# A change to a kernel

A Trainium2 kernel in raw Bass. Each change is traced through the code before it is run; then its result is given, and at the end why.

## The inputs

From the reference program:

~~~python
kernel_name = 'mk_decoder_postln_d2_seqx_r8_3d9e60'
~~~

The reference program's inputs, by name, type and shape:

~~~text
x: float32 [4, 256, 256]
ctx_2048: float32 [4, 256, 256]
L0_attn_Wq: float32 [256, 2048]
L0_attn_Wk: float32 [256, 2048]
L0_attn_Wv: float32 [256, 2048]
L0_attn_Wo: float32 [2048, 256]
L0_xattn_decay: float32 [1, 16, 1]
L0_ffn_norm_w: float32 [256]
L0_ffn_gate_w: float32 [32, 256]
L0_ffn_w13: float32 [32, 256, 256]
L0_ffn_w2: float32 [32, 128, 256]
L0_ffn_shared_gate_w: float32 [256, 128]
L0_ffn_shared_up_w: float32 [256, 128]
L0_ffn_shared_down_w: float32 [128, 256]
L1_attn_w_q: float32 [256, 2048]
L1_attn_w_kv: float32 [256, 1024]
L1_attn_w_dense: float32 [2048, 256]
L1_xattn_Wi: float32 [768, 16]
L1_xattn_bi: float32 [16]
L1_xattn_Wf: float32 [768, 16]
L1_xattn_bf: float32 [16]
L1_xattn_ln_scale: float32 [256]
L1_ffn_gate_weight: float32 [64, 256]
L1_ffn_inv_mapping: int32 [8, 8]
L1_ffn_mask_up_W: float32 [8, 256, 8]
L1_ffn_gate_W: float32 [8, 176, 256]
L1_ffn_gate_qa: float32 [8, 8, 8, 256]
L1_ffn_gate_qb: float32 [8, 8, 176, 8]
L1_ffn_gate_scale: float32 [8, 176]
L1_ffn_up_W: float32 [8, 176, 256]
L1_ffn_up_qa: float32 [8, 8, 8, 256]
L1_ffn_up_qb: float32 [8, 8, 176, 8]
L1_ffn_up_scale: float32 [8, 176]
L1_ffn_down_W: float32 [8, 256, 176]
L1_ffn_down_qa: float32 [8, 8, 8, 176]
L1_ffn_down_qb: float32 [8, 8, 256, 8]
L1_ffn_down_scale: float32 [8, 256]
L1_ffn_sh_gate_W: float32 [352, 256]
L1_ffn_sh_up_W: float32 [352, 256]
L1_ffn_sh_down_W: float32 [256, 352]
~~~

## The kernel

This version passes the check below. Parts that the changes do not touch are left out, as marked.

~~~python
from contextlib import ExitStack
import concourse.bass as bass
from concourse import mybir
import numpy as np
P = 128
B, S, D = 4, 256, 256
T = B * S
NT = T // P
DC = D // P
QT = S // P
HALF = T // 2
H, HD = 16, 128
# ... lines 13 to 22 left out
AX = mybir.AxisListType.X
# ... lines 24 to 33 left out
    def sb(self, name, shape, dt=F32):
        return self.stack.enter_context(self.nc.sbuf_tensor(name, shape, dt))
    def at(self, name, shape, address, dt=F32):
        return self.nc.alloc_sbuf_tensor_at(name, shape, dt, offset=address)
    def ps(self, name, shape, dt=F32):
        return self.stack.enter_context(self.nc.psum_tensor(name, shape, dt))
    def sem(self, name):
        if not self.sems:
            self.stack.callback(self.clear)
        self.sems.append(self.nc.alloc_semaphore(name=name))
        return self.sems[-1]
# ... lines 45 to 50 left out
        for sem in self.sems:
# ... lines 52 to 57 left out
    for _ in range(times):
# ... lines 59 to 246 left out
class MaskedAttend(Attend):
# ... lines 248 to 264 left out
    def maxima(self, dve, n, b):
# ... lines 266 to 268 left out
        for i, cells in enumerate((slice(0, P), slice(P, P + S))):
            done = dve.tensor_tensor_reduce(self.probs[:, b, cells], self.score_ps[:, r, cells], self.k.mask_bf[:, cells],
                                            -1.0, 3e38, ALU.add, ALU.min, self.nmax[:, b, i:i + 1])
        done.then_inc(self.maxed, 1)
# ... lines 273 to 278 left out
def layer0_attention(nc, k, I):
    with ExitStack() as stack:
# ... lines 281 to 291 left out
        at = MaskedAttend(m, k, "a0", k.y)
        squared = m.sem("a0_squared")
        x_high, x_low = m.sem("a0_x_high"), m.sem("a0_x_low")
# ... lines 295 to 312 left out
        with nc.Block() as block:
            @block.sync
            def _(sp):
# ... lines 316 to 331 left out
                rows = SLOTS // P // ZERO_DMAS
                for h in range(3, H):
# ... lines 334 to 337 left out
                    if i < ZERO_DMAS:
                        sp.dma_start(k.slots[i * P * rows:(i + 1) * P * rows, :].rearrange("(p r) d -> p (r d)", p=P),
                                     k.zeros[:, None, :].to_broadcast([P, rows * D // k.zeros.shape[1],
                                                                       k.zeros.shape[1]])).then_inc(k.zeroed, 16)
            @block.tensor
            def _(pe):
                def project(h, pair, par, c):
# ... lines 345 to 352 left out
                    if h == 0:
                        pe.wait_ge(x_low, DC * (half + 1))
# ... lines 355 to 366 left out
                    else:
                        tokens = slice(half * HALF, (half + 1) * HALF)
# ... lines 369 to 403 left out
            def _(dve):
# ... lines 405 to 416 left out
                dve.memset(k.zeros[:, :], 0.0).then_inc(k.zeros_ready, 1)
                dve.memset(k.minus_half[:, :], -0.5)
                for half in range(2):
                    tokens = slice(half * HALF, (half + 1) * HALF)
                    for kc in range(DC):
                        dve.wait_ge(x_high, DC * half + kc + 1)
                        dve.tensor_tensor(x_l[:, kc, tokens], k.xT[:, kc, tokens], x_h[:, kc, tokens], ALU.subtract
                                          ).then_inc(x_low, 1)
# ... lines 425 to 490 left out
            def _(act):
# ... lines 492 to 502 left out
                for half in range(2):
                    tokens = slice(half * HALF, (half + 1) * HALF)
                    act.wait_ge(k.x_in[half], 16 * DC)
                    for kc in range(DC):
                        act.activation(x_h[:, kc, tokens], k.xT[:, kc, tokens], ACT.Copy).then_inc(x_high, 1)
# ... lines 508 to 532 left out
SLOTS = E0 * CAP
ZERO_DMAS = 4
# ... lines 535 to 816 left out
def layer0_experts(nc, k, I):
    RING = 4
    with ExitStack() as stack:
        m = Memory(nc, stack)
        rows = m.sb("e_rows", [P, RING, 2, D])
# ... lines 822 to 884 left out
            def _(pool):
                def cut_low(e, r):
                    pool.wait_ge(w_high, e + 1)
                    pool.tensor_tensor(w13_p.l[:, r], w13[:, r], w13_p.h[:, r], ALU.subtract).then_inc(w_low, 1)
                with pool.Fori(0, E0 // RING) as rnd:
                    for r in range(RING):
                        cut_low(RING * rnd + r, r)
# ... lines 892 to 939 left out
            def _(act):
                def keep_rows(e, r):
                    act.wait_ge(turned, e + 1)
                    at_least(act, up_done, e - 1)
                    act.activation(rowsT.h[:, r % 2, :], turn_ps[:, r % 2, :], ACT.Copy).then_inc(rowsT_high, 1)
                def cut_high(e, r, rnd):
                    act.wait_ge(w_in[r], 16 * (rnd + 1))
                    at_least(act, up_done, e - RING + 1)
                    act.activation(w13_p.h[:, r], w13[:, r], ACT.Copy).then_inc(w_high, 1)
                cut_high(0, 0, 0)
                keep_rows(0, 0)
                cut_high(1, 1, 0)
                def emit(rnd, first, last):
                    for r in range(RING):
                        e = RING * rnd + r
                        if not (last and r == RING - 1):
                            keep_rows(e + 1, (r + 1) % RING)
                        if not (last and r >= RING - 2):
                            cut_high(e + 2, (r + 2) % RING, rnd + (r >= RING - 2))
                        act.wait_ge(up_done, e + 1)
                        at_least(act, act_done, e - 1)
                        act.activation(silu[:, r % 2, :], up_ps[:, r % 2, 0:CAP], ACT.Silu).then_inc(silu_done, 1)
                rounds(act, emit, beside=layer1_prefetch)
            @block.vector
            def _(dve):
                def keep_out(e, r, rnd):
                    dve.wait_ge(down_done, e + 1)
                    at_least(dve, stored[r], 16 * rnd)
                    dve.tensor_copy(out[:, r, :, :].rearrange("p s d -> p (s d)"), down_ps[:, r % 2, :]
                                    ).then_inc(out_kept, 1)
                def rows_low(e, r):
                    dve.wait_ge(rowsT_high, e + 1)
                    dve.tensor_tensor(rowsT.l[:, r % 2, :], turn_ps[:, r % 2, :], rowsT.h[:, r % 2, :], ALU.subtract
                                      ).then_inc(rowsT_low, 1)
                rows_low(0, 0)
                def emit(rnd, first, last):
                    for r in range(RING):
                        e = RING * rnd + r
                        if not (last and r == RING - 1):
                            rows_low(e + 1, (r + 1) % RING)
                        dve.wait_ge(silu_done, e + 1)
                        at_least(dve, down_done, e - 1)
                        dve.tensor_tensor(actT[:, r % 2, :], silu[:, r % 2, :], up_ps[:, r % 2, CAP:2 * CAP], ALU.mult
                                          ).then_inc(act_done, 1)
                        if not (first and r == 0):
                            keep_out(e - 1, (r - 1) % RING, rnd - (r == 0))
                rounds(dve, emit, peeled=2)
                keep_out(E0 - 1, RING - 1, E0 // RING - 1)
def norm_tail(block, k, ln, turn_ps, turned, extra_pe=None, pe_after=None, act_after=None, act_first=None):
# ... lines 989 to 991 left out
    def _(act):
        if act_first:
            act_first(act)
        for t in range(NT + LAG + 1):
            if t < NT:
                ln.squares(act, t)
            u = t - LAG - 1
            if u >= 0:
                act.wait_ge(turned, u + 1)
                act.activation(k.xT[:, :, u * P:(u + 1) * P],
                               turn_ps[:, u % 2, 0:D].rearrange("p (c s) -> p c s", c=DC), ACT.Copy
                               ).then_inc(k.xT_ready, 1)
                if act_after and u:
                    act_after(act, u - 1)
        if act_after:
            act_after(act, NT - 1)
    @block.tensor
    def _(pe):
        if extra_pe:
            extra_pe(pe)
        for t in range(NT):
            pe.wait_ge(ln.normed, t + 1)
            if t >= 2:
                pe.wait_ge(k.xT_ready, base + t - 1)
            for c in range(DC):
                last = pe.transpose(turn_ps[:, t % 2, c * P:(c + 1) * P], k.x[:, t, c * P:(c + 1) * P], k.ident[:, :])
            last.then_inc(turned, 1)
            if pe_after and t:
                pe.wait_ge(k.xT_ready, base + t)
                pe_after(pe, t - 1)
        if pe_after:
            pe.wait_ge(k.xT_ready, base + NT)
            pe_after(pe, NT - 1)
# ... lines 1025 to 1035 left out
def layer1_attention(nc, k, I):
    UNITS = B * H
    STEPS = 2 * H
    with ExitStack() as stack:
# ... lines 1040 to 1042 left out
        w_p, x_p = Parts(m, "a1_w", [P, 2, DC, HD]), k.c_p
# ... lines 1044 to 1046 left out
        at = MaskedAttend(m, k, "a1", k.h)
        fetched = k.fetched
        part = m.sem("a1_part")
        w_in = [m.sem("a1_w_in0"), m.sem("a1_w_in1")]
        w_high, w_low = m.sem("a1_w_high"), m.sem("a1_w_low")
        x_low = m.sem("a1_x_low")
# ... lines 1053 to 1055 left out
        EARLY = 4
        first = [("x", 0), ("v", 0), ("x", 1), ("v", 1), ("kb", (0, 0)), ("qb", (0, 0)), ("qb", (1, 0)),
# ... lines 1058 to 1072 left out
        def got(t, j):
            row = TOP0 * t + j
# ... lines 1075 to 1082 left out
        with nc.Block() as block:
            @block.sync
            def _(sp):
                for step in range(STEPS):
                    at_least(sp, w_low, step - 1)
                    head = step % H
                    sp.dma_start(w[:, step % 2], I["L1_attn_w_q"][:, head * HD:(head + 1) * HD
                                                                  ].rearrange("(c p) d -> p c d", p=P)
                                 ).then_inc(w_in[step % 2], 16)
                    if step == 6:
                        layer1_loads(sp, k, I)
                    if step == 20:
                        sp.wait_ge(job_kept, number["k", 7] + 1)
                        sp.dma_start(k.spread_w, I["spread"]).then_inc(k.spread_in, 16)
                sp.wait_ge(at.turned, UNITS)
                sp.dma_start(k.c_tok[:, :, :], I["ctx_2048"].rearrange("b (t p) d -> p (b t) d", p=P)
                             ).then_inc(k.ctx1_in, 16)
# ... lines 1100 to 1137 left out
            def _(pe):
                def job(kind, which):
# ... lines 1140 to 1160 left out
                    elif kind == "qb":
                        step, b = which
                        pe.wait_ge(w_low, step + 1)
                        pe.wait_ge(x_low, 2 * b + 2)
# ... lines 1165 to 1173 left out
                    else:
                        half = which // H
                        pe.wait_ge(w_low, which + 1)
                        pe.wait_ge(x_low, 4 * half + 4)
# ... lines 1178 to 1205 left out
            def _(dve):
                parts = [0]
                def add(t):
                    dve.wait_ge(fetched[t], TOP0 * 16)
                    for j in range(TOP0 - 1):
                        dve.scalar_tensor_tensor(k.y[:, t, :], got(t, j), k.weight[:, t, j:j + 1], k.y[:, t, :],
                                                 ALU.mult, ALU.add).then_inc(part, 1)
                        parts[0] += 1
                        dve.wait_ge(part, parts[0])
# ... lines 1215 to 1221 left out
                def low(t):
                    cells = slice(t * P, (t + 1) * P)
                    dve.wait_ge(job_kept, number["x", t] + 1)
                    dve.tensor_tensor(x_p.l[:, :, cells], k.xT[:, :, cells], x_p.h[:, :, cells], ALU.subtract
                                      ).then_inc(x_low, 1)
# ... lines 1227 to 1260 left out
            def _(act):
                def keep(kind, which):
# ... lines 1263 to 1265 left out
                    if kind == "x":
# ... lines 1267 to 1269 left out
                        done = act.activation(x_p.h[:, :, cells], both, ACT.Copy)
                    elif kind == "v":
                        done = act.activation(v[:, which, :], from_, ACT.Copy)
                    elif kind == "kb":
                        g, b = which
                        done = act.activation(kT[:, g, b * S:(b + 1) * S], from_[:, 0:S], ACT.Copy)
                    elif kind == "qb":
                        step, b = which
                        done = act.activation(q[:, 2 * b + step, :], from_[:, 0:S], ACT.Copy, scale=HD ** -0.5)
                    elif kind == "k":
                        half, g = divmod(which, GROUPS)
                        done = act.activation(kT[:, g, half * HALF:(half + 1) * HALF], from_, ACT.Copy)
                    else:
                        r = 2 * (which % 2)
                        done = act.activation(q[:, r:r + 2, :].rearrange("p t d -> p (t d)"), from_, ACT.Copy,
                                              scale=HD ** -0.5)
                    done.then_inc(job_kept, 1)
# ... lines 1287 to 1320 left out
def layer1_project(nc, k, I):
# ... lines 1322 to 1324 left out
    with ExitStack() as stack:
# ... lines 1326 to 1332 left out
        rounded = m.at("p1_rounded", [P, H, T], k.ctxT_at, F32R)
        projected = m.sem("p1_projected")
        c_high, c_low = m.sem("p1_c_high"), m.sem("p1_c_low")
# ... lines 1336 to 1340 left out
        def tokens(t):
            return slice(t * P, (t + 1) * P)
        def heads_w(i):
            return slice(i * HEADS_W, (i + 1) * HEADS_W)
        def heads_c(i):
            return slice(i * HEADS_C, (i + 1) * HEADS_C)
        def high_of(t, heads):
            return first_h[:, heads, :] if t == 1 else rounded[:, heads, tokens(t - 2)]
        def low_of(t, heads):
            return rounded[:, heads, tokens(t)]
        with nc.Block() as block:
            @block.tensor
            def _(pe):
                def turn(t):
                    pe.wait_ge(ln.normed, t + 1)
                    if t >= 2:
                        pe.wait_ge(k.xT_ready, base + t - 1)
                    for c in range(DC):
                        last = pe.transpose(turn_ps[:, t % 2, c * P:(c + 1) * P], k.x[:, t, c * P:(c + 1) * P],
                                            k.ident[:, :])
                    last.then_inc(turned, 1)
                pe.wait_ge(k.wo1_in, 16)
                for h in range(H):
                    last = pe.matmul(y_ps[:, 0, 0:D], k.ctxT[:, h, tokens(0)], k.wo[:, h, :], start=h == 0,
                                     stop=h == H - 1)
                last.then_inc(projected, 1)
                for t in range(1, NT):
                    at_least(pe, ln.summed, t - 1)
                    for h in range(H):
                        if h % HEADS_C == 0:
                            pe.wait_ge(low, CUTS * (t - 1) + h // HEADS_C + 1)
                        if t == 1 and h % HEADS_W == 0:
                            pe.wait_ge(wo_low, h // HEADS_W + 1)
                        last = product(pe, y_ps[:, t % 2, 0:D], (high_of(t, h), low_of(t, h)),
                                       (wo_h[:, h, :], wo_l[:, h, :]), h == 0, h == H - 1)
                    last.then_inc(projected, 1)
                    turn(t - 1)
                turn(NT - 1)
            @block.vector
            def _(dve):
                def cut_low(t, i):
                    dve.wait_ge(high, CUTS * (t - 1) + i + 1)
                    dve.tensor_tensor(low_of(t, heads_c(i)), k.ctxT[:, heads_c(i), tokens(t)], high_of(t, heads_c(i)),
                                      ALU.subtract).then_inc(low, 1)
                for what, i in CUT_ORDER:
                    if what == "c":
                        cut_low(1, i)
                        continue
                    dve.wait_ge(wo_high, i + 1)
                    dve.tensor_tensor(wo_l[:, heads_w(i), :], k.wo[:, heads_w(i), :], wo_h[:, heads_w(i), :],
                                      ALU.subtract).then_inc(wo_low, 1)
                for t in range(NT):
                    dve.wait_ge(projected, t + 1)
                    dve.scalar_tensor_tensor(ln.t[:, t, :], y_ps[:, t % 2, 0:D], 1.0, k.x[:, t, :], ALU.mult,
                                             ALU.add, accum_out=ln.sum[:, t:t + 1]).then_inc(ln.summed, 1)
                    ln.mean(dve, t)
                    if t + 2 < NT:
                        cut_low(t + 2, 0)
                    ln.apply(dve, t)
                    if t + 2 < NT:
                        cut_low(t + 2, 1)
                    if t in (2, 4):
# ... lines 1403 to 1408 stand in the diff
                    ln.power(pool, t)
            @block.scalar
            def _(act):
                def cut_high(t, i):
                    if t >= 2:
                        act.wait_ge(projected, t - 1)
                    act.activation(high_of(t, heads_c(i)), k.ctxT[:, heads_c(i), tokens(t)], ACT.Copy).then_inc(high, 1)
                def keep_turned(t):
                    act.wait_ge(turned, t + 1)
                    act.activation(k.xT[:, :, tokens(t)], turn_ps[:, t % 2, 0:D].rearrange("p (c s) -> p c s", c=DC),
                                   ACT.Copy).then_inc(k.xT_ready, 1)
                act.wait_ge(k.wo1_in, 16)
                for what, i in CUT_ORDER:
                    if what == "c":
                        cut_high(1, i)
                    else:
                        act.activation(wo_h[:, heads_w(i), :], k.wo[:, heads_w(i), :], ACT.Copy).then_inc(wo_high, 1)
                for t in range(NT):
                    if t + 2 < NT:
                        cut_high(t + 2, 0)
                    ln.squares(act, t)
                    if t + 2 < NT:
# ... lines 1431 to 1437 stand in the diff
                        act.activation(k.c_p.h[:, t // 2, :], k.cT[:, t // 2, :], ACT.Copy).then_inc(c_high, 1)
                    if t:
# ... lines 1440 to 1445 stand in the diff
ROWS = P // B
GROUP = P // VW
# ... lines 1448 to 1455 stand in the diff
        i_ps, f_ps = m.ps("g_i_ps", [P, 512]), m.ps("g_f_ps", [P, 512])
        turn_ps = m.ps("g_turn_ps", [P, 512])
        f, mag, e, ln1, logf, F, g, M, mm, nm, least = (m.sb(f"g_{n}", [P, S]) for n in
                                                        ("f", "mag", "e", "ln1", "logf", "F", "g", "M", "m", "nm",
                                                         "least"))
        nM, left, left2 = (m.sb(f"g_{n}", [P, CAUSAL]) for n in ("nM", "left", "left2"))
# ... lines 1462 to 1469 stand in the diff
        step = m.sem("g_step")
        f_biased = m.sem("g_f_biased")
        mag_done = m.sem("g_mag_done")
# ... lines 1473 to 1475 left out
        nM_done = m.sem("g_nM_done")
# ... lines 1477 to 1480 left out
        v_zero = m.sem("g_v_zero")
        w_joined = m.sem("g_w_joined")
        with nc.Block() as block:
            @block.tensor
            def _(pe):
                pe.wait_ge(k.ctx1_in, k.ctx1_loads)
                pe.wait_ge(k.xT_ready, k.xT_count)
                for n, (ps, w) in enumerate(((f_ps, k.w_f), (i_ps, k.w_i))):
                    for c in range(2 * DC):
                        if c == DC:
                            pe.wait_ge(w_joined, n + 1)
                        moving = k.xT if c < DC else k.cT
                        for b in range(B):
                            last = pe.matmul(ps[b * ROWS:(b + 1) * ROWS, 0:S], w[:, c, :],
# ... lines 1495 to 1510 stand in the diff
                    pe.wait_ge(done, 1)
                    for s in range(QT):
                        last = pe.transpose(turn_ps[:, n * S + s * P:n * S + (s + 1) * P], rows[:, s * P:(s + 1) * P],
# ... lines 1514 to 1516 left out
            def _(act):
                act.wait_ge(k.spread_in, 16)
                act.wait_ge(k.xT_ready, k.xT_count)
                for c in range(DC):
                    act.activation(x_p.h[:, c, :], k.xT[:, c, :], ACT.Copy).then_inc(x_high, 1)
                act.wait_ge(gates, 1)
                act.activation(f[:, :], f_ps[:, 0:S], ACT.Identity, bias=k.b_f[:, 0:1]).then_inc(f_biased, 1)
                act.activation(mag[:, :], f_ps[:, 0:S], ACT.Abs, bias=k.b_f[:, 0:1]).then_inc(mag_done, 1)
                act.wait_ge(mag_done, 1)
                act.activation(e[:, :], mag[:, :], ACT.Exp, scale=-1.0).then_inc(e_done, 1)
                act.wait_ge(e_done, 1)
                act.activation(ln1[:, :], e[:, :], ACT.Ln, bias=1.0).then_inc(ln_done, 1)
                for n in BY_ACT:
                    act.wait_ge(stacked, n + 1)
                    act.activation(stack_of(k, n), st_ps[:, n % 4, :], ACT.Copy
                                   ).then_inc(kept_a, 1)
                act.wait_ge(nm_done, 1)
                act.activation(least[:, :], nm[:, :], ACT.Exp).then_inc(least_done, 1)
            @block.vector
            def _(dve):
# ... lines 1537 to 1545 left out
                for c in range(DC):
                    dve.wait_ge(x_high, c + 1)
                    dve.tensor_tensor(x_p.l[:, c, :], k.xT[:, c, :], x_p.h[:, c, :], ALU.subtract).then_inc(x_low, 1)
# ... lines 1549 to 1561 left out
                with nc.allow_low_precision("the rest goes to the next part"):
                    chain(dve.tensor_copy(parts[:, 0, :], nM[:, :]))
                    chain(dve.tensor_tensor(left[:, :], nM[:, :], parts[:, 0, :], ALU.subtract))
                    chain(dve.tensor_copy(parts[:, 1, :], left[:, :]))
                    chain(dve.tensor_tensor(left2[:, :], left[:, :], parts[:, 1, :], ALU.subtract))
                    dve.tensor_copy(parts[:, 2, :], left2[:, :]).then_inc(nM_done, 1)
                chain(dve.tensor_tensor(mm[:, :], F[:, :], M[:, :], ALU.add))
                dve.tensor_scalar(nm[:, :], mm[:, :], -1.0, 88.0, ALU.mult, ALU.min).then_inc(nm_done, 1)
                for n in BY_DVE:
                    dve.wait_ge(stacked, n + 1)
                    dve.tensor_copy(stack_of(k, n), st_ps[:, n % 4, :]
                                    ).then_inc(kept_v, 1)
                dve.wait_ge(turned, 2)
# ... lines 1575 to 1595 stand in the diff
        self.k = k
        self.raw = k.cT[:, 0, :].rearrange("p (q h w) -> p q h w", q=QT, h=LH)
        self.hv, hc0, self.sq, self.hs = (k.y[:, 2 * i:2 * i + 2, :].rearrange("p q (h w) -> p q h w", h=LH)
                                          for i in range(4))
        self.hc = [hc0, k.cT[:, 1, 2 * D:4 * D].rearrange("p (q h w) -> p q h w", q=QT, h=LH)]
        self.norm, self.normed, self.rnorm = (m.sb(f"hn_{n}", [P, QT, LH]) for n in ("norm", "normed", "rnorm"))
# ... lines 1602 to 1609 left out
    def wide(self, a):
        return self.by_head(a)[:, :, :, None].to_broadcast([P, QT, LH, LW])
# ... lines 1612 to 1617 left out
    def do(self, dve, b, i):
        k = self.k
        heads = slice(ROWS * b, ROWS * b + LH)
        hc, var, rstd = self.hc[b % 2], self.var[:, b % 2, :], self.rstd[:, b % 2, :]
        at_least(dve, self.step, self.steps)
        if i == 0:
            dve.wait_ge(self.raw_kept, GROUPS_B * (b + 1))
            done = dve.scalar_tensor_tensor(self.rnorm[:, :, :], self.raw[:, :, :, LW], -1.0, self.raw[:, :, :, LW],
                                            ALU.mult, ALU.max)
        elif i == 1:
            done = dve.tensor_tensor(self.norm[:, :, :], self.rnorm[:, :, :], k.least[:, :, heads], ALU.max)
        elif i == 2:
            done = dve.tensor_scalar(self.normed[:, :, :], self.norm[:, :, :], 1e-6, None, ALU.add)
        elif i == 3:
            done = dve.reciprocal(self.rnorm[:, :, :], self.normed[:, :, :])
        elif i == 4:
            dve.tensor_tensor(self.hv, self.raw[:, :, :, 0:LW],
                              self.rnorm[:, :, :, None].to_broadcast([P, QT, LH, LW]), ALU.mult
                              ).then_inc(self.h_read, 1)
            dve.wait_ge(self.h_read, b + 1)
            done = dve.tensor_reduce(self.by_head(self.hsum), self.hv, AX, ALU.add)
        elif i == 5:
            done = dve.tensor_scalar(self.nmu[:, :], self.hsum[:, :], -1.0 / LW, None, ALU.mult)
        elif i == 6:
            done = dve.tensor_tensor(hc, self.hv, self.wide(self.nmu), ALU.add)
        elif i == 7:
            done = dve.tensor_tensor(self.sq, hc, hc, ALU.mult)
        elif i == 8:
            done = dve.tensor_reduce(self.by_head(self.ssq), self.sq, AX, ALU.add)
        elif i == 9:
            dve.tensor_scalar(var, self.ssq[:, :], 1.0 / LW, 1e-6, ALU.mult, ALU.add
                              ).then_inc(self.var_done, 1)
            return
        elif i == 10:
            dve.wait_ge(self.rstd_done, b + 1)
            done = dve.tensor_tensor(self.hs, hc, self.wide(rstd), ALU.mult)
        else:
            done = dve.tensor_tensor(k.h[:, QT * b:QT * (b + 1), :],
# ... lines 1656 to 1658 left out
        done.then_inc(self.step, 1)
# ... lines 1660 to 1665 left out
class TokenTurn:
    def __init__(self, k, m, tag, banks, first):
        self.k, self.banks, self.first = k, banks, first
        self.base = k.xT_count - first
        self.turned = m.sem(f"{tag}_turned")
    def turn(self, pe, t):
        k = self.k
        pe.wait_ge(k.ln_e.normed, t + 1)
        bank = self.banks[(t - self.first) % len(self.banks)]
        if t - self.first >= len(self.banks):
# ... lines 1676 to 1679 left out
    def keep(self, act, t):
        k = self.k
        act.wait_ge(self.turned, t - self.first + 1)
        bank = self.banks[(t - self.first) % len(self.banks)]
        act.activation(k.xT[:, :, t * P:(t + 1) * P], bank[:, 0:D].rearrange("p (c s) -> p c s", c=DC), ACT.Copy
                       ).then_inc(k.xT_ready, 1)
EARLY = NT // 2
def layer1_lstm(nc, k, I):
    Z_RING, QK_RING = 2, 4
    DECS = 6
    STRIP = 4 * LW
    with ExitStack() as stack:
# ... lines 1692 to 1695 left out
        v_b = m.sb("l_v_b", [P, QT, LH, VW])
        hT = m.sb("l_hT", [P, 2, S])
        g_b = m.sb("l_g_b", [P, 2, QT, LH])
# ... lines 1699 to 1702 left out
        tokens = TokenTurn(k, m, "l_x", [z_ps[:, 0, :], z_ps[:, 1, :]], 0)
# ... lines 1704 to 1711 left out
        v_ready = m.sem("l_v_ready")
        mixed = m.sem("l_mixed")
        hT_kept = m.sem("l_hT_kept")
# ... lines 1715 to 1720 stand in the diff
                pool.wait_ge(v_clear, 1)
                pool.memset(v_b[:, :, :, LW:LW + 1], 1.0).then_inc(v_ones, 1)
                hn.power(pool, 0)
                ln.power(pool, 0)
                ln.power(pool, 1)
                hn.power(pool, 1)
                ln.power(pool, 2)
                ln.power(pool, 3)
            @block.tensor
            def _(pe):
                pe.wait_ge(k.sel_in, 16 * 2)
                def exponents(n):
                    if n >= LH * B:
                        return
                    b, h = n // LH, n % LH
                    at_least(pe, exped, n - Z_RING + 1)
                    z = z_ps[:, n % Z_RING, :]
                    pe.matmul(z.rearrange("p (a s) -> p a s", a=2)[:, :, 0:P], k.ident_bf[:, :],
                              k.after_bf[:, :].rearrange("p (a s) -> p a s", a=2), start=True, stop=False,
                              skip_group_check=True)
                    pe.matmul(z[:, 0:CAUSAL], k.sel[:, h, :], k.nM_rows[:, b, :], start=False, stop=True,
                              skip_group_check=True).then_inc(z_done, 1)
                def products(n):
                    if n >= LH * B:
# ... lines 1745 to 1750 stand in the diff
                            rows = slice(i * STRIP, (i + 1) * STRIP)
                            last = pe.matmul(qk_ps[:, (n + i) % QK_RING, to], k.key_stack[rows, c, keys_at:keys_at + P],
                                             k.x_stack[rows, c, x_at], start=True, stop=True,
                                             tile_position=(i * STRIP, 0))
                    last.then_inc(qk_done, 2)
                def mix(G):
                    b, g = divmod(G, GROUPS_B)
# ... lines 1758 to 1768 left out
                def turn(G):
                    pe.wait_ge(hT_kept, G + 1)
                    at_least(pe, hn.raw_kept, G)
                    for q in range(QT):
                        last = pe.transpose(turn_ps[:, q * P:(q + 1) * P], hT[:, G % 2, q * P:(q + 1) * P],
# ... lines 1774 to 1777 left out
                for n in range(LH * B):
# ... lines 1779 to 1789 left out
                pe.wait_ge(exped, LH * B)
                tokens.turn(pe, 0)
                turn(B * GROUPS_B - 1)
                for t in range(1, EARLY):
                    tokens.turn(pe, t)
            @block.scalar
            def _(act):
                def keep_hT(G):
                    act.wait_ge(mixed, G + 1)
                    at_least(act, turned, G - 1)
                    act.activation(hT[:, G % 2, :], hT_ps[:, 0:S], ACT.Copy).then_inc(hT_kept, 1)
                def keep_raw(G):
                    b, g = divmod(G, GROUPS_B)
# ... lines 1803 to 1808 left out
                for n in range(LH * B):
                    b, h = n // LH, n % LH
                    if n % LH == 0:
# ... lines 1812 to 1829 left out
                tokens.keep(act, 0)
                keep_raw(B * GROUPS_B - 1)
                for t in range(1, EARLY):
                    tokens.keep(act, t)
            @block.vector
            def _(dve):
                def fetch(b):
                    at_least(dve, exped, LH * (b - 1))
                    dve.tensor_copy(g_b[:, b % 2], k.g_tok[:, :, ROWS * b:ROWS * b + LH]).then_inc(batch_ready, 1)
                def values(b):
                    dve.tensor_copy(v_b[:, :, :, 0:LW], k.c_tok[:, QT * b:QT * (b + 1), :].rearrange(
                        "p q (h w) -> p q h w", h=LH)).then_inc(v_ready, 1)
# ... lines 1842 to 1871 left out
KR = K1 * R1
# ... lines 1873 to 1877 left out
def layer1_route(nc, k, I):
    with ExitStack() as stack:
# ... lines 1880 to 1905 left out
        tokens = TokenTurn(k, m, "s_x", [x_ps, turn_ps], EARLY)
# ... lines 1907 to 1939 left out
            def _(sp):
                sp.dma_start(inv_i[:, :], I["inv_mapping"].to_broadcast([P, E1])).then_inc(loaded, 16)
                k.ew.load(sp, 0)
                k.ew.load(sp, 1)
# ... lines 1944 to 2229 left out
        self.I = I
# ... lines 2231 to 2254 left out
        r, I, w_in = e % 2, self.I, self.w_in[e % 2]
# ... lines 2256 to 2328 left out
def layer1_experts(nc, k, I, O):
    with ExitStack() as stack:
# ... lines 2331 to 2374 left out
        with nc.Block() as block:
            @block.sync
            def _(sp):
                for e in range(2, F1):
                    ew.load(sp, e)
                for t in range(NT):
                    sp.wait_ge(ln.normed, t + 1)
                    sp.dma_start(y_out[:, t, :], k.x[:, t, :]).then_inc(k.y_stored, 16)
                sp.wait_ge(k.y_stored, 16 * NT)
            @block.gpsimd
            def _(pool):
                pool.memset(act1[:, :], 0.0).then_inc(cleared, 1)
                for e in range(1, F1):
                    ew.scale(pool, e)
                    ew.cut_mu_low(pool, e)
                    ew.cut_up_low(pool, e)
                    ew.cut_lora_low(pool, e)
                    ew.cut_dqa_low(pool, e)
                    ew.cut_down_low(pool, e)
                for t in range(0, NT, 2):
                    power_of_two(pool, t)
            @block.tensor
            def _(pe):
# ... lines 2398 to 2423 left out
                def gate_up_lora(n):
# ... lines 2425 to 2428 left out
                    for left, right in ((lora.h, aw_p.l), (lora.h, aw_p.h), (lora.l, aw_p.h)):
                        for j in range(2):
                            rows = slice(j * KR, (j + 1) * KR)
# ... lines 2432 to 2537 left out
            def _(dve):
                def keep_xe(n):
                    for c in range(DC):
                        dve.wait_ge(xe_proj, DC * n + c + 1)
                        at_least(dve, xe_high, DC * (n - 1) + c + 1)
                        dve.tensor_tensor(xe[:, c, :], xe_ps[:, c, :], k.xT[:, c, n % 2 * HALF:(n % 2 + 1) * HALF],
# ... lines 2544 to 2621 left out
def layer1(nc, k, I, O):
    with ExitStack() as stack:
        k.ctxT_at = -(-nc.sbuf_base // 32) * 32
        k.ctxT = Memory(nc, stack).sb("attnT1", [P, H, T])
# ... lines 2626 to 2628 left out
    k.sh1_up = k.hT[:, :, 0:2 * SH]
    k.sh1_down = k.wo1[:, 12:12 + SH_TILES, :]
    k.gate_w1 = k.wo1[:, 15, 0:DC * E1].rearrange("p (c e) -> p c e", c=DC)
    with ExitStack() as stack:
        m = Memory(nc, stack)
        k.g_tok = m.sb("g_tok", [P, QT, P])
# ... lines 2635 to 2643 stand in the diff
    with ExitStack() as stack:
        m = Memory(nc, stack)
        k.softT = [m.sb(f"softT{i}", [P, T], F32R) for i in range(2)]
        k.scalar = m.sb("scalar", [P, NT, F1])
# ... lines 2648 to 2659 stand in the diff
    k.head_scale = m.sb("head_scale", [P, D])
    k.iota1 = m.sb("iota1", [P, E1])
    k.iota_p = m.sb("iota_p", [P, 1])
# ... lines 2663 to 2666 left out
                (k.iota_p[:, :], "iota_p"), (k.ones[:, :], "ones1")]
    k.ctx1_loads = 16 * (DC + 1 + len(k.loads1))
def constants1():
# ... lines 2670 to 2681 stand in the diff
            for half in range(2):
                for again in range(2):
                    rep[f, again * SIDE + f % 4 * K1 + j, half * KR + j * R1:half * KR + (j + 1) * R1] = 1.0
    after = np.where(np.arange(P)[:, None] > np.arange(P)[None, :], -1e30, 0.0)
    return {"sel": sel, "rep1": rep, "after_bf": np.concatenate([after, after], 1).astype(mybir.dt.np(BF16)),
            "spread": spread.reshape(P, -1), "iota1": np.tile(np.arange(E1, dtype=np.float32), (P, 1)),
            "iota_p": np.arange(P, dtype=np.float32)[:, None], "ones1": np.ones((P, 1), np.float32)}
def layouts1(a):
    c = np.ascontiguousarray
    z = lambda *s: np.zeros(s, np.float32)
    def gate_rows(w):
        w = np.concatenate([w, z(3 * D, ROWS - LH)], 1)
        return c(w.reshape(GATE_K, P, ROWS).transpose(1, 0, 2))
    def gate_bias(v):
        return np.tile(np.concatenate([v, z(ROWS - LH)]), B)[:, None]
# ... lines 2697 to 2700 left out
    def tiles(g, u):
        gap = np.zeros(g.shape[:-1] + (KR - REST,), np.float32)
        return np.concatenate([g[..., :P], u[..., :P], g[..., P:], gap, u[..., P:], gap], -1)
    lora = np.concatenate([tiles(gqb, np.zeros_like(uqb)), tiles(np.zeros_like(gqb), uqb)], 1)
    gap = z(F1, KR - REST, D)
    down = np.concatenate([dW[:, :P], dW[:, P:], gap, dqb], 1)
    dqa2 = np.concatenate([z(F1, P, KR), dqa[:, :P]], 2)
    dqa3 = np.concatenate([np.concatenate([z(F1, REST, KR), dqa[:, P:]], 2), z(F1, P - REST, P)], 1)
    mu = z(F1, P, D)
    for f in range(F1):
        for again in range(3):
            at = again * SIDE + f % 4 * K1
            mu[f, at:at + K1] = a["L1_ffn_mask_up_W"][f].T
    pad = z(D, SH - ISH)
    return {"w_i": gate_rows(a["L1_xattn_Wi"]), "w_f": gate_rows(a["L1_xattn_Wf"]),
            "b_i": gate_bias(a["L1_xattn_bi"]), "b_f": gate_bias(a["L1_xattn_bf"]),
            "head_scale": np.tile(a["L1_xattn_ln_scale"], (P, 1)),
            "inv_mapping": a["L1_ffn_inv_mapping"].reshape(1, E1), "gate1_wT": c(a["L1_ffn_gate_weight"].T),
            "shared1_up": np.concatenate([a["L1_ffn_sh_gate_W"].T, pad, a["L1_ffn_sh_up_W"].T, pad], 1),
            "shared1_down": np.concatenate([a["L1_ffn_sh_down_W"].T, z(SH - ISH, D)], 0),
            "up1": np.concatenate([tiles(gW, uW), gqa, uqa], 2), "lora1": lora,
            "up_scale1": tiles(a["L1_ffn_gate_scale"], a["L1_ffn_up_scale"]), "down1": down,
            "dqa1": np.concatenate([dqa2, dqa3], 1), "mu1": mu}
def load_x(sp, k, I, half):
    tokens = slice(half * HALF, (half + 1) * HALF)
    for c in range(DC):
        sp.dma_start(k.xT[:, c, tokens], I["xT"][c * P:(c + 1) * P, tokens]).then_inc(k.x_in[half], 16)
# ... lines 2728 to 2747 left out
def build(nc, I, O):
    with ExitStack() as stack:
# ... lines 2750 to 2752 left out
        k.xT = m.sb("xT", [P, DC, T])
        k.cT = m.sb("cT", [P, DC, T])
# ... lines 2755 to 2763 left out
        k.sh_up = m.sb("sh_up", [P, DC, 2 * I0])
        k.sh_down = m.sb("sh_down", [P, D])
        k.weight = m.sb("weight", [P, NT, TOP0])
# ... lines 2767 to 2772 stand in the diff
            m.sem(n) for n in ("x_tok_loaded", "ctx_loaded", "consts", "wo0_in"))
        k.x_in = [m.sem("x_in0"), m.sem("x_in1")]
        k.turns_in, k.masks_in = m.sem("turns_in"), m.sem("masks_in")
        k.xT_ready, k.hT_ready = m.sem("xT_ready"), m.sem("hT_ready")
        k.zeros_ready = m.sem("zeros_ready")
        k.zeroed, k.scattered = m.sem("zeroed"), m.sem("scattered")
# ... lines 2779 to 2784 stand in the diff
        layer1_memory(m, k)
        k.h = m.sb("h", [P, NT, D])
        k.hT = m.sb("hT", [P, DC, T])
        k.y_at = -(-nc.sbuf_base // 32) * 32
        k.y = m.sb("y_moe", [P, NT, D])
        with ExitStack() as inner:
            mi = Memory(nc, inner)
            k.ctxT = mi.sb("attnT", [P, H, T])
            k.wo = mi.sb("wo", [P, H, D])
            k.cos_q, k.cos_k, k.sin_q, k.sin_k = (mi.sb(n, [P, S]) for n in ("cos_q", "cos_k", "sin_q", "sin_k"))
            k.zeros = mi.sb("zeros", [P, 1024])
# ... lines 2796 to 2798 left out
        k.w_kv, k.c_tok, k.wo = k.hT, k.h, k.wo1
        layer0_experts(nc, k, I)
        k.least = m.sb("least", [P, QT, P])
        k.hn = HeadNorm(m, k)
# ... lines 2803 to 2810 stand in the diff
        k.kT1 = mk.sb("kT1", [P, GROUPS, T])
        k.v1 = mk.sb("v1", [P, NT, KV])
        layer1(nc, k, I, O)
def constants():
    freqs = (1.0 / 10000.0 ** (np.arange(0, HD, 2, dtype=np.float32) / HD)).astype(np.float32)
    ang = np.outer(np.arange(S, dtype=np.float32), freqs)
    cos, sin = (np.repeat(f(ang).astype(np.float32).T, 2, 0) for f in (np.cos, np.sin))
    sin[0::2] *= -1.0
    scale = np.float32(1.0 / np.sqrt(HD))
    late = np.where(np.arange(P)[None, :] > np.arange(P)[:, None], -1e30, 0.0)
    mask = np.concatenate([late, 0 * late, late], 1)
    return {"ident": np.eye(P, dtype=np.float32), "ident_bf": np.eye(P).astype(mybir.dt.np(BF16)),
            "mask_bf": mask.astype(mybir.dt.np(BF16)), "cos_q": cos * scale, "cos_k": cos, "sin_q": sin * scale,
            "sin_k": sin, "before_bf": np.triu(np.ones((P, P)), 1).astype(mybir.dt.np(BF16)),
            "ones_bf": np.ones((P, P), mybir.dt.np(BF16)),
            "iota_e": np.tile(np.arange(E0, dtype=np.float32), (P, 1))}
def layouts(a):
    c = np.ascontiguousarray
    return {"xT": c(a["x"].reshape(T, D).T), "ctxT": c(a["ctx_2048"].reshape(T, D).T),
            "decay": c(np.repeat(a["L0_xattn_decay"].reshape(H), D // H).reshape(DC, P).T),
            "norm_w": np.tile(a["L0_ffn_norm_w"], (P, 1)), "gate_wT": c(a["L0_ffn_gate_w"].T),
            "shared_up": np.concatenate([a["L0_ffn_shared_gate_w"], a["L0_ffn_shared_up_w"]], 1)}
USED = ("L0_attn_Wk", "L0_attn_Wo", "L0_attn_Wq", "L0_attn_Wv", "L0_ffn_shared_down_w", "L0_ffn_w13", "L0_ffn_w2",
        "L1_attn_w_dense", "L1_attn_w_kv", "L1_attn_w_q", "L1_ffn_down_scale", "after_bf", "b_f", "b_i",
        "before_bf", "cos_k", "cos_q", "ctxT", "ctx_2048", "decay", "down1", "dqa1", "gate1_wT", "gate_wT",
        "head_scale", "ident", "ident_bf", "inv_mapping", "iota1", "iota_e", "iota_p", "lora1",
        "mask_bf", "mu1", "norm_w", "ones1", "ones_bf", "rep1", "sel", "shared1_down", "shared1_up",
        "shared_up", "sin_k", "sin_q", "spread", "up1", "up_scale1", "w_f", "w_i", "x", "xT")
def kernel(**inputs):
    import concourse.bacc as bacc
    from concourse.bass_utils import run_bass_kernel_spmd
    a = {name: np.ascontiguousarray(v) for name, v in inputs.items()}
# ... lines 2843 to 2847 left out
    arrays, I = {}, {}
    for name in sorted(USED):
        v = a[name]
        arrays[f"in_{name}_dram"] = np.ascontiguousarray(v)
        I[name] = nc.dram_tensor(f"in_{name}_dram", v.shape, mybir.dt.from_np(v.dtype), kind="ExternalInput").ap()
    O = {"y": nc.dram_tensor("out_0_dram", (B, S, D), F32, kind="ExternalOutput").ap()}
# ... lines 2854 to 2858 left out
~~~

## The check

Each version is built for the chip and then run in the instruction-level simulator with its race detector on. The run must end, and the outputs must be finite and agree with the reference within bounds. A version can fail by a data race, a semaphore race, a deadlock, NaN or inf, wrong values, a read of memory that it has not written, or a refusal by the build. The simulator fills memory that was never written with NaN and refuses most reads of bytes that still belong to an earlier tile.

## Change 1, to the kernel above

~~~diff
--- before.py
+++ after.py
@@ -1403,6 +1403,13 @@
                         dve.wait_ge(c_high, t // 2)
                         dve.tensor_tensor(k.c_p.l[:, t // 2 - 1, :], k.cT[:, t // 2 - 1, :], k.c_p.h[:, t // 2 - 1, :],
                                           ALU.subtract).then_inc(c_low, 1)
+            @block.sync
+            def _(sp):
+                for c in range(DC):
+                    for part, (done, rows) in enumerate(((c_high, k.c_rows[0]), (c_low, k.c_rows[1]))):
+                        sp.wait_ge(done, c + 1)
+                        sp.dma_start(k.key_parts[part * D + c * P:part * D + (c + 1) * P, :], rows[:, c, :]
+                                     ).then_inc(k.keys_stored, 16)
             @block.gpsimd
             def _(pool):
                 for t in range(NT):
@@ -1431,7 +1438,7 @@
                         cut_high(t + 2, 1)
                     if t == 1:
                         act.wait_ge(k.spread_in, 16)
-                        act.activation(k.spread[:, :, :, :, :].rearrange("p a b c r -> p (a b c r)"), k.spread_w,
+                        act.activation(k.spread[:, :, :, :].rearrange("p b c r -> p (b c r)"), k.spread_w,
                                        ACT.Copy)
                     if t in (0, 2):
                         act.wait_ge(k.ctx1_in, k.ctx1_loads)
@@ -1440,6 +1447,7 @@
                         keep_turned(t - 1)
                 keep_turned(NT - 1)
 LH, LW = 16, 16
+KEY_LOADS = 8
 STACKS = LH // 2
 VW = 32
 GATE_K = 3 * D // P
@@ -1448,8 +1456,16 @@
 GROUPS_B = LH // GROUP
 NQ = QT * LH
 def stack_of(k, n):
-    of_x, c, half = n // (2 * STACKS), n // 2 % STACKS, n % 2
-    return (k.x_stack if of_x else k.key_stack)[:, c, half * HALF:(half + 1) * HALF]
+    c, half = divmod(n, 2)
+    return k.x_stack[:, c, half * HALF:(half + 1) * HALF]
+def load_keys(sp, k, half):
+    tokens = slice(half * HALF, (half + 1) * HALF)
+    for part in range(2):
+        source = k.key_parts[part * D:(part + 1) * D, tokens].rearrange("(c i w) t -> i w c t", i=2, w=LW)
+        for i in range(2):
+            for again in range(2):
+                first = i * 4 * LW + part * 2 * LW + again * LW
+                sp.dma_start(k.key_rows[first:first + LW, :, tokens], source[i]).then_inc(k.keys_in[half], 16)
 def layer1_gates(nc, k, I):
     with ExitStack() as stack:
         m = Memory(nc, stack)
@@ -1462,8 +1478,8 @@
         parts = m.sb("g_parts", [P, 3, CAUSAL], BF16)
         x_p = Parts(m, "g_x", [P, DC, T])
         st_ps = m.ps("g_st_ps", [P, 4, 512])
-        BY_DVE = [n for n in range(4 * STACKS) if n >= 12 and n % 2]
-        BY_ACT = [n for n in range(4 * STACKS) if n not in BY_DVE]
+        BY_DVE = [11, 13, 15]
+        BY_ACT = [n for n in range(2 * STACKS) if n not in BY_DVE]
         x_high, x_low = m.sem("g_x_high"), m.sem("g_x_low")
         stacked, kept_a, kept_v = m.sem("g_stacked"), m.sem("g_kept_a"), m.sem("g_kept_v")
         gates = m.sem("g_gates")
@@ -1495,16 +1511,14 @@
                                              moving[:, c % DC, b * S:(b + 1) * S], start=c == 0, stop=c == 2 * DC - 1,
                                              tile_position=(0, b * ROWS))
                     last.then_inc(gates, 1)
-                for n in range(4 * STACKS):
-                    of_x, c, half = n // (2 * STACKS), n // 2 % STACKS, n % 2
+                pe.wait_ge(x_low, DC)
+                for n in range(2 * STACKS):
+                    c, half = divmod(n, 2)
                     at_least(pe, kept_a, sum(before <= n - 4 for before in BY_ACT))
                     at_least(pe, kept_v, sum(before <= n - 4 for before in BY_DVE))
-                    if n == 2 * STACKS:
-                        pe.wait_ge(x_low, DC)
                     tokens = slice(half * HALF, (half + 1) * HALF)
-                    whole = x_p if of_x else k.c_p
-                    for part, x in enumerate((whole.h, whole.l)):
-                        last = pe.matmul(st_ps[:, n % 4, :], k.spread[:, of_x, part, c % 4, :], x[:, c // 4, tokens],
+                    for part, x in enumerate((x_p.h, x_p.l)):
+                        last = pe.matmul(st_ps[:, n % 4, :], k.spread[:, part, c % 4, :], x[:, c // 4, tokens],
                                          start=part == 0, stop=part == 1)
                     last.then_inc(stacked, 1)
                 for n, (rows, done) in enumerate(((g, g_done), (least, least_done))):
@@ -1575,21 +1589,34 @@
                 dve.tensor_copy(k.g_tok[:, :, :].rearrange("p s q -> p (s q)"), turn_ps[:, 0:S])
                 dve.tensor_copy(k.least[:, :, :].rearrange("p s q -> p (s q)"), turn_ps[:, S:2 * S]).then_inc(kept, 1)
                 dve.wait_ge(kept, 1)
+            def spread_rows(queue, b):
+                for i in range(3):
+                    queue.dma_start(k.nM_rows[i * ROWS:i * ROWS + LH, b, :], parts[b * ROWS:b * ROWS + LH, i, :]
+                                    ).then_inc(k.nM_in[b], 16)
             @block.gpsimd
             def _(pool):
                 pool.memset(k.nM_rows[:, :, :], 0.0).then_inc(v_zero, 1)
+                pool.wait_ge(v_zero, 1)
+                pool.wait_ge(nM_done, 1)
+                spread_rows(pool, 2)
+                spread_rows(pool, 3)
+                for b in (2, 3):
+                    pool.wait_ge(k.nM_in[b], 16 * 3)
             @block.sync
             def _(sp):
-                sp.wait_ge(nM_done, 1)
-                sp.wait_ge(v_zero, 1)
-                for b in range(B):
-                    for i in range(3):
-                        sp.dma_start(k.nM_rows[i * ROWS:i * ROWS + LH, b, :], parts[b * ROWS:b * ROWS + LH, i, :]
-                                     ).then_inc(k.nM_in, 16)
+                sp.wait_ge(k.keys_stored, 16 * 2 * DC)
+                load_keys(sp, k, 0)
+                sp.dma_start(k.sel[:, :, :], I["sel"]).then_inc(k.sel_in, 16)
+                sp.dma_start(k.after_bf[:, :], I["after_bf"]).then_inc(k.sel_in, 16)
                 sp.dma_start(k.gate_w1, I["gate1_wT"].rearrange("(c p) e -> p c e", p=P)).then_inc(k.sh1_in, 16)
                 sp.dma_start(k.sh1_up, I["shared1_up"].rearrange("(c p) e -> p c e", p=P)).then_inc(k.sh1_in, 16)
                 sp.dma_start(k.sh1_down, I["shared1_down"].rearrange("(c p) e -> p c e", p=P)).then_inc(k.sh1_in, 16)
-                sp.wait_ge(k.nM_in, 16 * B * 3)
+                sp.wait_ge(v_zero, 1)
+                sp.wait_ge(nM_done, 1)
+                spread_rows(sp, 0)
+                spread_rows(sp, 1)
+                for b in (0, 1):
+                    sp.wait_ge(k.nM_in[b], 16 * 3)
 class HeadNorm:
     STEPS = 12
     def __init__(self, m, k):
@@ -1715,6 +1742,9 @@
         turned = m.sem("l_turned")
         AT_HEAD = {9: (0, 1, 2, 3), 10: (4,), 11: (5, 6), 12: (7,), 13: (8,), 14: (9,)}
         with nc.Block() as block:
+            @block.sync
+            def _(sp):
+                load_keys(sp, k, 1)
             @block.gpsimd
             def _(pool):
                 pool.memset(v_b[:, :, :, :], 0.0).then_inc(v_clear, 1)
@@ -1745,6 +1775,8 @@
                         return
                     at_least(pe, C_done, n + 2 - QK_RING)
                     b, c = n // LH, n % LH // 2
+                    if n % (2 * LH) == 0:
+                        pe.wait_ge(k.keys_in[n // (2 * LH)], 16 * KEY_LOADS)
                     for keys_at, x_at, to in ((b * S, slice(b * S, (b + 1) * S), slice(0, S)),
                                               (b * S + P, slice(b * S + P, (b + 1) * S), slice(S, CAUSAL))):
                         for i in range(2):
@@ -2635,9 +2667,12 @@
         k.nM_rows = m.sb("nM_rows", [P, B, CAUSAL], BF16)
         k.sel = m.sb("sel", [P, LH, P], BF16)
         k.after_bf = m.sb("after_bf", [P, S], BF16)
-        k.x_stack, k.key_stack = (m.sb(n, [P, STACKS, T], F32R) for n in ("x_stack", "key_stack"))
-        k.nM_in, k.sel_in = m.sem("nM_in"), m.sem("sel_in")
-        layer1_lstm_load(nc, k, I)
+        k.x_stack = m.sb("x_stack", [P, STACKS, T], F32R)
+        key_at = -(-nc.sbuf_base // 32) * 32
+        k.key_stack = m.sb("key_stack", [P, STACKS, T], F32R)
+        k.key_rows = m.at("key_rows", [P, STACKS, T], key_at)
+        k.nM_in, k.sel_in = [m.sem(f"nM_in{b}") for b in range(B)], m.sem("sel_in")
+        k.keys_in = [m.sem("keys_in0"), m.sem("keys_in1")]
         layer1_gates(nc, k, I)
         layer1_lstm(nc, k, I)
     k.c_stack.close()
@@ -2648,12 +2683,6 @@
         k.ew = ExpertWeights(m, k, I)
         layer1_route(nc, k, I)
         layer1_experts(nc, k, I, O)
-def layer1_lstm_load(nc, k, I):
-    with nc.Block() as block:
-        @block.sync
-        def _(sp):
-            sp.dma_start(k.sel[:, :, :], I["sel"]).then_inc(k.sel_in, 16)
-            sp.dma_start(k.after_bf[:, :], I["after_bf"]).then_inc(k.sel_in, 16)
 def layer1_memory(m, k):
     k.w_i, k.w_f = m.sb("w_i", [P, GATE_K, ROWS]), m.sb("w_f", [P, GATE_K, ROWS])
     k.b_i, k.b_f = m.sb("b_i", [P, 1]), m.sb("b_f", [P, 1])
@@ -2670,12 +2699,11 @@
     sel = np.zeros((P, LH, P), mybir.dt.np(BF16))
     for h in range(LH):
         sel[h:3 * ROWS:ROWS, h] = 1.0
-    spread = np.zeros((P, 2, 2, 4, P), np.float32)
+    spread = np.zeros((P, 2, 4, P), np.float32)
     for row in range(P):
         for c in range(4):
             feature = c * 2 * LW + row // (4 * LW) * LW + row % LW
-            spread[feature, 0, row // (2 * LW) % 2, c, row] = 1.0
-            spread[feature, 1, row // LW % 2, c, row] = LW ** -0.5
+            spread[feature, row // LW % 2, c, row] = LW ** -0.5
     rep = np.zeros((F1, P, P), np.float32)
     for f in range(F1):
         for j in range(K1):
@@ -2767,6 +2795,7 @@
         k.to_slot = m.sb("to_slot", [P, NT, TOP0], I32)
         k.from_slot = m.sb("from_slot", [P, NT, TOP0], I32)
         k.slots = nc.dram_tensor("slots", [SLOTS, D], F32, kind="Internal").ap()
+        k.key_parts = nc.dram_tensor("key_parts", [2 * D, T], F32, kind="Internal").ap()
         k.out_slots = nc.dram_tensor("out_slots", [SLOTS, D], F32, kind="Internal").ap()
         k.minus_half = m.sb("minus_half", [P, 1])
         k.x_tok_loaded, k.ctx_loaded, k.consts, k.wo0_in = (
@@ -2779,6 +2808,7 @@
         k.stored = [m.sem(f"e_stored{r}") for r in range(4)]
         k.xT_count = 0
         k.spread_in = m.sem("spread_in")
+        k.keys_stored = m.sem("keys_stored")
         k.y_stored = m.sem("y_stored")
         k.sh1_in = m.sem("sh1_in")
         k.fetched = [m.sem(f"c_fetched{t}") for t in range(NT)]
@@ -2803,8 +2833,10 @@
         k.ln_e = NormState(m, k, "ln_e", k.h, k.cT[:, 1, 0:2 * D].rearrange("p (a d) -> p a d", a=2))
         k.c_stack = stack.enter_context(ExitStack())
         mc = Memory(nc, k.c_stack)
+        c_at = -(-nc.sbuf_base // 32) * 32
         k.c_p = Parts(mc, "c_p", [P, DC, T])
-        k.spread_w, k.spread = k.hT[:, :, :].rearrange("p c t -> p (c t)"), mc.sb("spread", [P, 2, 2, 4, P], F32R)
+        k.c_rows = [mc.at(f"c_rows{part}", [P, DC, T], c_at + part * 4 * DC * T) for part in range(2)]
+        k.spread_w, k.spread = k.hT[:, 0, :], mc.sb("spread", [P, 2, 4, P], F32R)
         k.kv_stack = stack.enter_context(ExitStack())
         mk = Memory(nc, k.kv_stack)
         k.kT1_at = -(-nc.sbuf_base // 32) * 32
~~~

### Trace

1. The hunks, in order.
- layer1_project, new SP block: four DMAs from `k.c_rows[0/1][:, c, :]` to DRAM `k.key_parts`, gated by `c_high`/`c_low`, incrementing `k.keys_stored`.
- The ACT copy into `k.spread` loses one axis.
- `KEY_LOADS = 8`.
- `stack_of` addresses only `x_stack`; new `load_keys` writes `k.key_rows`, increments `k.keys_in[half]`.
- `BY_DVE = [11, 13, 15]`, `BY_ACT` over 16 jobs.
- PE stacking loop: 16 jobs, `x_low` wait hoisted.
- `spread_rows` split between Pool (b = 2, 3) and SP (b = 0, 1); `nM_in` per b; SP also issues `load_keys(0)`, `sel`, `after_bf`.
- layer1_lstm: SP issues `load_keys(1)`; PE waits on `keys_in`.
- `key_rows` aliases `key_stack` at `key_at`; `layer1_lstm_load` removed.
- The `spread` constant drops the key half.
- `key_parts`, `keys_stored`, `c_rows` (alias at `c_at`), `spread_w = k.hT[:, 0, :]`.

2. Stores to `key_parts`. ACT writes `c_p.h[:, t // 2]` at t = 0, 2, so `c_high` goes 1, 2. DVE writes `c_p.l[:, t // 2 - 1]` at t = 2, 4, so `c_low` goes 1, 2. SP waits `c_high >= 1`, `c_low >= 1`, `c_high >= 2`, `c_low >= 2`, each before reading the matching part and chunk. Each semaphore has one producing engine. Destination rows 0:128, 256:384, 128:256, 384:512 are disjoint and cover the tensor. Four DMAs give 64, and `sp.wait_ge(k.keys_stored, 16 * 2 * DC)` asks for 64, the full count. The DRAM write-then-read is ordered by that wait.

3. Do the `c_rows` aliases hold the bytes of `c_p`? The offsets are `c_at` and `c_at + 4*2*1024 = c_at + 8192`. That fits h then l, 4 bytes per element, contiguous. `c_p` was formerly a matmul operand beside the F32R `spread`, and the Parts class that fixes dtype and order is left out. Under the names `c_rows0/1` nothing is ever written. The DMA reads bytes written under the name of `c_p`. The passing code holds an alias, `rounded` at `k.ctxT_at`, but there `rounded` is written under its own name (`high_of`, `low_of`) before PE reads it under that name. The new read is of a different kind.

4. Who writes `key_stack` after the change? Before, `stack_of` returned `k.key_stack` slices for n < 16, written by ACT and DVE copies. After, `stack_of` returns `x_stack` only. The only writes to those addresses are `sp.dma_start(k.key_rows[first:first + LW, :, tokens], ...)`, under the name `key_rows`. PE still reads `k.key_stack[rows, c, keys_at:keys_at + P]`. So the tensor `key_stack` is allocated, never written under its own name, and read. Physically the bytes are there. The simulator "refuses most reads of bytes that still belong to an earlier tile"; here the last writer is a different tensor on the same addresses, `key_rows`, allocated later than `key_stack`. In step 3 the case is closer to the rule's wording: `c_rows` is allocated after `c_p`, and the bytes it reads were last written as `c_p`, the earlier tensor. That read meets the stated refusal, and it comes first in time, in layer1_project at c = 0, part 0.

5. Is there a build obstacle? The aliases are F32 by the default of `at`, and `key_parts` is F32, so these SP DMAs do not cast. The Trainium skill, page "DMA: Bandwidth & Descriptors", says a float32r destination always casts and casts belong to GpSimd; the F32 alias avoids that. In `load_keys` the source `source[i]` is [w = 16, c = 8, t = 512] and the destination [16 partitions, 8, 512]. Partitions come from dim 0, the last dim is a contiguous 2 KiB run, 128 descriptors per DMA. `spread_rows` from Pool copies BF16 to BF16. Both are legal. Whether the builder checks that an F32R matmul operand was produced as F32R is not shown by the printed lines.

6. Layout of the keys. Old mapping: feature = c·32 + (row // 64)·16 + row % 16 within chunk c // 4, with part = row // 32 % 2 for keys and weight 1.0. New: `first = i*64 + part*32 + again*16`. For i = 0, part 0: rows 0, 16; part 1: rows 32, 48; i = 1: rows 64, 80, 96, 112. So row // 64 = i, row // 32 % 2 = part. The source index is (c·2 + i)·16 + w = 32c + 16i + w for c in 0..7; c = 5 gives 160 + 16i + w = chunk 1, (5 % 4)·32 + 16i + w. Both agree, and all 128 partitions are covered. The x side keeps `row // LW % 2` and the scale 0.25. The values would be right.

7. `keys_in`. Each half has 2·2·2 = 8 DMAs, total 128 = `16 * KEY_LOADS`. `products` is called in pairs (`qk_done` by 2); n = 0 waits on half 0, n = 32 on half 1. n = 0..31 is b = 0, 1, tokens 0:512; n = 32..63 is b = 2, 3, tokens 512:1024. Half 1 is written while PE reads half 0, on disjoint columns. Full-count waits, no ambiguity.

8. Stacking loop. `BY_ACT` = 0..10, 12, 14. Bank n % 4 is reused after job n − 4 is kept. n = 4: `kept_a >= 1`. n = 12: `kept_a >= 9`, `kept_v` 0. n = 15: jobs ≤ 11 give `kept_a >= 11`, `kept_v >= 1`. Can the cycle lock? PE needs `x_low >= 2` first; DVE produces it after `x_high`, which ACT produces before waiting on `gates`. ACT's copies follow `ln_done`; DVE's chain reaches job 11 without needing later PE work in the printed lines. PE's transposes on `g_done`, `least_done` come after the loop, and ACT finishes job 14 before `nm_done`. No cycle appears.

9. `spread`. The constant is [128, 2·4·128 = 1024]; `k.hT[:, 0, :]` is [128, 1024]; the ACT view `p (b c r)` is 1024. Shapes agree. `k.sh1_up = k.hT[:, :, 0:2 * SH]` is now loaded earlier within the gates block, without `nM_done`; the ACT read of `spread_w` lies in the earlier layer1_project block, whose end behaviour is not printed.

10. `nM_rows`. Pool waits `v_zero`, then `nM_done`; SP waits both. Each b receives 3 DMAs, 48, waited in full before the block ends. The lstm block's own reads come in the next block; any wait on `k.nM_in` in lines left out cannot be checked. The removed block carried no waits; `pe.wait_ge(k.sel_in, 16 * 2)` still covers `sel` and `after_bf`. Their destinations and those of `key_rows` are fresh allocations over earlier scopes, written after the block boundary.

11. Space: `spread` shrinks by 4 KiB, the aliases add nothing.

12. Weighing. Counts, layouts and waits close. The open point is the two cross-name reads: `c_rows` over bytes written as `c_p`, and `key_stack` over bytes written as `key_rows`, with no write under the reading name. If the simulator tracks raw Bass bytes by address only, the version passes. If it tracks ownership by tensor, as the stated refusal indicates, the first store from `k.c_rows[0][:, 0, :]` is refused on every schedule, ahead of any race. The forecast is a refused read of memory belonging to another tensor.

Verdict before the run: it reads memory that it has not written, or goes out of bounds (chance of passing: 40 in 100).

### Result

The version read memory that it had not written, or went out of bounds.

~~~text
RuntimeError: Attempt to read data for sbuf tensor c_rows0_5604 (id: 124) accessed memory that's potentially conflicting with
  - c_p_h (line 35, 
~~~

## Trying a fix

Steps 3 and 4 found it: `c_rows0` (id 124) is the read refused over `c_p_h`, where the message is cut. `key_stack` over `key_rows` repeats the slip. Each tensor needs one name; `key_stack`, likely F32R as printed, can then be loaded by Pool's casting DMA.

~~~diff
--- before.py
+++ after.py
@@ -1407,5 +1407,5 @@
             def _(sp):
                 for c in range(DC):
-                    for part, (done, rows) in enumerate(((c_high, k.c_rows[0]), (c_low, k.c_rows[1]))):
+                    for part, (done, rows) in enumerate(((c_high, k.c_p.h), (c_low, k.c_p.l))):
                         sp.wait_ge(done, c + 1)
                         sp.dma_start(k.key_parts[part * D + c * P:part * D + (c + 1) * P, :], rows[:, c, :]
@@ -1459,5 +1459,5 @@
     c, half = divmod(n, 2)
     return k.x_stack[:, c, half * HALF:(half + 1) * HALF]
-def load_keys(sp, k, half):
+def load_keys(pool, k, half):
     tokens = slice(half * HALF, (half + 1) * HALF)
     for part in range(2):
@@ -1466,5 +1466,5 @@
             for again in range(2):
                 first = i * 4 * LW + part * 2 * LW + again * LW
-                sp.dma_start(k.key_rows[first:first + LW, :, tokens], source[i]).then_inc(k.keys_in[half], 16)
+                pool.dma_start(k.key_stack[first:first + LW, :, tokens], source[i]).then_inc(k.keys_in[half], 16)
 def layer1_gates(nc, k, I):
     with ExitStack() as stack:
@@ -1597,4 +1597,6 @@
             def _(pool):
                 pool.memset(k.nM_rows[:, :, :], 0.0).then_inc(v_zero, 1)
+                pool.wait_ge(k.keys_stored, 16 * 2 * DC)
+                load_keys(pool, k, 0)
                 pool.wait_ge(v_zero, 1)
                 pool.wait_ge(nM_done, 1)
@@ -1605,6 +1607,4 @@
             @block.sync
             def _(sp):
-                sp.wait_ge(k.keys_stored, 16 * 2 * DC)
-                load_keys(sp, k, 0)
                 sp.dma_start(k.sel[:, :, :], I["sel"]).then_inc(k.sel_in, 16)
                 sp.dma_start(k.after_bf[:, :], I["after_bf"]).then_inc(k.sel_in, 16)
@@ -1743,9 +1743,7 @@
         AT_HEAD = {9: (0, 1, 2, 3), 10: (4,), 11: (5, 6), 12: (7,), 13: (8,), 14: (9,)}
         with nc.Block() as block:
-            @block.sync
-            def _(sp):
-                load_keys(sp, k, 1)
             @block.gpsimd
             def _(pool):
+                load_keys(pool, k, 1)
                 pool.memset(v_b[:, :, :, :], 0.0).then_inc(v_clear, 1)
                 pool.wait_ge(v_clear, 1)
@@ -2669,7 +2667,5 @@
         k.after_bf = m.sb("after_bf", [P, S], BF16)
         k.x_stack = m.sb("x_stack", [P, STACKS, T], F32R)
-        key_at = -(-nc.sbuf_base // 32) * 32
         k.key_stack = m.sb("key_stack", [P, STACKS, T], F32R)
-        k.key_rows = m.at("key_rows", [P, STACKS, T], key_at)
         k.nM_in, k.sel_in = [m.sem(f"nM_in{b}") for b in range(B)], m.sem("sel_in")
         k.keys_in = [m.sem("keys_in0"), m.sem("keys_in1")]
@@ -2834,7 +2830,5 @@
         k.c_stack = stack.enter_context(ExitStack())
         mc = Memory(nc, k.c_stack)
-        c_at = -(-nc.sbuf_base // 32) * 32
         k.c_p = Parts(mc, "c_p", [P, DC, T])
-        k.c_rows = [mc.at(f"c_rows{part}", [P, DC, T], c_at + part * 4 * DC * T) for part in range(2)]
         k.spread_w, k.spread = k.hT[:, 0, :], mc.sb("spread", [P, 2, 4, P], F32R)
         k.kv_stack = stack.enter_context(ExitStack())
~~~

Stores now read `c_p` under the name ACT and DVE wrote, and the loads write the `key_stack` that PE reads. An F32R source counts as float32, so SP still does not cast; Pool's loads may. Pool waits for all 64 of `keys_stored`, and counts of 128 per half stay. Space is unchanged. Risks are the build's handling of the F32R cast and a later fault that the refusal hid. Chance of passing: 72 in 100.

The patched version was refused by the build.

~~~text
ValueError: only gpsimd can initiate dmas that cast (dtypes that differ, or float32r to float32r), but attempted to cast in_=AP(tensor=SBTensorHandle(name='c_p_h', shape=VecI64([128, 2, 1024]), dtype=dt.float32r, base_partition=0, manual_sbuf_range=None, manual_base_name=None, donated_from=None), offset=0, ap=[[2048, 128], [1, 1024]], const_val=None, runtime_checks=(), dep_tracking_offset=None) to out=AP(tensor=DRamTensorHandle(name='key_parts', shape=VecI64([512, 1024]), dtype=dt.float32, base_partition=0, manual_sbuf_range=None, manual_base_name=None, donated_from=None), offset=0, ap=[[1024, 128], [1, 1024]], const_val=None, runtime_checks=(), dep_tracking_offset=None)
  line 2839, in build: layer1(nc, k, I, O)
  line 2657, in layer1: layer1_project(nc, k, I)
  line 1406, in layer1_project: @block.sync
[cut]
~~~

### A second try, on top of the first

The first patch fell short: the build refuses its store from `c_p_h` to `key_parts`, and whether the refused read is gone is not yet shown, since nothing ran. The message gives `in_` as float32r [128, 2, 1024] and `out` as float32 [512, 1024], and lets only gpsimd start a DMA whose dtypes differ. Line 1406 is the `@block.sync` block in `layer1_project`, so SP starts it; the first forecast wrongly took float32r to float32 as no cast. The four stores can come from Pool, reading `k.c_p.h` and `k.c_p.l` under their own names. Placed after Pool's `ln.power` loop, their waits cannot hold up that loop. The loads into `key_stack` already come from Pool, and the other printed DMAs that the change adds keep one dtype.

~~~diff
--- before.py
+++ after.py
@@ -1404,15 +1404,13 @@
                         dve.tensor_tensor(k.c_p.l[:, t // 2 - 1, :], k.cT[:, t // 2 - 1, :], k.c_p.h[:, t // 2 - 1, :],
                                           ALU.subtract).then_inc(c_low, 1)
-            @block.sync
-            def _(sp):
-                for c in range(DC):
-                    for part, (done, rows) in enumerate(((c_high, k.c_p.h), (c_low, k.c_p.l))):
-                        sp.wait_ge(done, c + 1)
-                        sp.dma_start(k.key_parts[part * D + c * P:part * D + (c + 1) * P, :], rows[:, c, :]
-                                     ).then_inc(k.keys_stored, 16)
             @block.gpsimd
             def _(pool):
                 for t in range(NT):
                     ln.power(pool, t)
+                for c in range(DC):
+                    for part, (done, rows) in enumerate(((c_high, k.c_p.h), (c_low, k.c_p.l))):
+                        pool.wait_ge(done, c + 1)
+                        pool.dma_start(k.key_parts[part * D + c * P:part * D + (c + 1) * P, :], rows[:, c, :]
+                                       ).then_inc(k.keys_stored, 16)
             @block.scalar
             def _(act):
~~~

Every DMA with a float32r side now starts on Pool, so this refusal should go. ACT and DVE raise `c_high` and `c_low` to 2 without waiting for the stores, so Pool's waits end, and four stores still make `keys_stored` 64. Pool waits for that count before its loads. What remains is a fault that only the simulator's run can show, such as a race over a left-out use of the keys. Chance of passing: 77 in 100.

The patched version passed the check.

The pass confirms that reading and writing each tensor under its own name removes the refusal, and that the build takes the float32r DMAs from Pool; it was not run on a chip. It cures the alias, keeping the change's route through `key_parts`. It gives up SP's early stores: all four now follow Pool's `ln.power` loop, and Pool's `spread_rows` follows the first loads. Starting the stores inside that loop was another place, not tried here.

## Why change 1 failed

The rule comes from the check and the first message: in most reads, SBUF bytes last written under one tensor's name may not be read under another's. Before the change no SP store read `c_p` and `key_stack` was written under its own name, so neither pair existed. The build adds a rule: a float32r side makes a DMA cast, so Pool must start it.

On a chip (not run) likely only the checker objects: `c_high` orders the ACT write before the DMA, and the message places `c_rows0` on `c_p_h`. The layout of `Parts` is left out, so the exact match is unconfirmed.

The trace in hindsight. Steps 3 and 4 decided it. The message settles step 12's doubt: ownership is tracked per tensor. Step 3's placement of h at `c_at` rested on the left-out `Parts` class; the message confirms the overlap. The likely second fault, `key_stack` read over `key_rows`, was never reached, and the patched version does not have it. Its pass settles steps 9 and 10's left-out lines for the simulator only. On step 5's open point, the build accepted the failing and the patched version; what it refused in the first try was a cast from SP, the hazard that step 5 named for a float32r destination and that holds for a float32r source too.

To carry over. When a change adds an SBUF tensor at a fixed address over an existing one, check that each read is made under the name that last wrote those bytes. When the alias goes, check the dtypes again: a DMA between dtypes that differ, or with float32r on either side or on both, counts as a cast and has to start on Pool.
